# A change to a kernel

A Trainium2 kernel in raw Bass. Each change is traced through the code before it is run; then its result is given, and at the end why.

## The inputs

The reference program's inputs, by name, type and shape:

~~~text
x: float32 [128, 64, 256]
adj: float32 [64, 64]
L0_gnn_W1: float32 [512, 256]
L0_gnn_b1: float32 [512]
L0_gnn_g1: float32 [512]
L0_gnn_be1: float32 [512]
L0_gnn_W2: float32 [256, 512]
L0_gnn_b2: float32 [256]
L0_gnn_g2: float32 [256]
L0_gnn_be2: float32 [256]
L1_gnn_Wc: float32 [256, 256]
L1_gnn_bc: float32 [256]
L1_gnn_g1: float32 [256]
L1_gnn_be1: float32 [256]
L1_gnn_Wq: float32 [256, 256]
L1_gnn_Wk: float32 [256, 256]
L1_gnn_Wv: float32 [256, 256]
L1_gnn_Wo: float32 [256, 256]
L1_gnn_bo: float32 [256]
L1_gnn_g2: float32 [256]
L1_gnn_be2: float32 [256]
L1_gnn_W1: float32 [256, 512]
L1_gnn_b1: float32 [512]
L1_gnn_W2: float32 [512, 256]
L1_gnn_b2: float32 [256]
L1_gnn_g3: float32 [256]
L1_gnn_be3: float32 [256]
L2_gnn_Wg0: float32 [256, 256]
L2_gnn_bg0: float32 [256]
L2_gnn_Wg1: float32 [256, 256]
L2_gnn_bg1: float32 [256]
L2_gnn_Wih: float32 [4, 1024, 256]
L2_gnn_Whh: float32 [4, 1024, 256]
L2_gnn_bih: float32 [4, 1024]
L2_gnn_bhh: float32 [4, 1024]
L3_gnn_W: float32 [256, 256]
L3_gnn_a: float32 [512, 1]
~~~

## The kernel

This version passes the check below. Parts that the changes do not touch are left out, as marked.

~~~python
from contextlib import ExitStack
import concourse.bass as bass
from concourse import mybir
F32 = mybir.dt.float32
F16 = mybir.dt.float16
ALU = mybir.AluOpType
ACT = mybir.ActivationFunctionType
AX = mybir.AxisListType
P = 128
BATCH, NODES, DIM = 128, 64, 256
HID = 2 * DIM
HEADS = 4
# ... lines 13 to 15 left out
KT = DIM // P
HT = HID // P
TILE = 512
# ... lines 19 to 23 left out
BANKS = 4
EPS = 1e-5
WSCALE = 256.0
UNSCALE = 1.0 / WSCALE
SQUARES = 4
SQUARINGS = SQUARES * (ROUNDS - 1)
MASK_L1, MASK_L3 = 1.0e9, 1.0e30
# ... lines 31 to 38 left out
    at, place = 0, {}
# ... lines 40 to 43 left out
W_AT, W_COLS = weight_places()
# ... lines 45 to 51 left out
    at, place = 0, {}
# ... lines 53 to 92 left out
HALVES = 2
HALF = BLK // HALVES
HTOK = TILE // HALVES
HALF_BATCHES = HTOK // NODES
CELLS = [(1, 0, 0), (1, 0, HTOK // 2)]
CELLS += [(p, step, None) for p in range(2, SKIPS + 1) for step in range(p)]
NCELL = len(CELLS)
GATE_I, GATE_F, GATE_G, GATE_O = range(4)
# ... lines 101 to 121 left out
def build(nc, x, adj, adj_t, wpack, w3t, cols, rows, out):
    ctx = ExitStack()
    with ctx:
        def sb(name, shape, dt=F32):
            return ctx.enter_context(nc.sbuf_tensor(name, shape, dt))
        def sem(name):
            return ctx.enter_context(nc.semaphore(name))
        def sems(name):
            return [sem(f"{name}_{s}") for s in range(STREAMS)]
        w_hi = sb("w_hi", [P, W_COLS], F16)
        w_lo = sb("w_lo", [P, W_COLS], F16)
        col = sb("col", [P, C_COLS])
        row = sb("row", [P, len(ROWS), DIM])
        ident = sb("ident", [P, P])
        a_bd = sb("a_bd", [P, P])
# ... lines 137 to 146 stand in the diff
        setup = sb("setup", [P, 32])
        act_in = [sb(f"act_in_{s}", [P, KT, TILE]) for s in range(STREAMS)]
        xa = [sb(f"xa_{s}", [P, BLK, DIM]) for s in range(STREAMS)]
        t = [sb(f"t_{s}", [P, BLK, DIM]) for s in range(STREAMS)]
        x1 = [sb(f"x1_{s}", [P, BLK, DIM]) for s in range(STREAMS)]
        xb = [sb(f"xb_{s}", [P, BLK, DIM]) for s in range(STREAMS)]
        hl_a = [sb(f"hl_a_{s}", [P, 2, KT, TILE], F16) for s in range(STREAMS)]
        hl_b = [sb(f"hl_b_{s}", [P, 2, KT, TILE], F16) for s in range(STREAMS)]
        pool_mem = [sb(f"pool_mem_{s}", [P, 5 * KT * TILE]) for s in range(STREAMS)]
        stats = [sb(f"stats_{s}", [P, BLK, 6]) for s in range(STREAMS)]
# ... lines 157 to 168 left out
        ps = [ctx.enter_context(nc.psum_tensor(f"ps_{s}", [P, BANKS, 512], F32)) for s in range(STREAMS)]
# ... lines 170 to 186 left out
        def product(o, l, r, first, last):
            nc.tensor.matmul(o, l[0], r[0], start=first, stop=False, skip_group_check=True)
            nc.tensor.matmul(o, l[0], r[1], start=False, stop=False, skip_group_check=True)
            return nc.tensor.matmul(o, l[1], r[0], start=False, stop=last, skip_group_check=True)
# ... lines 191 to 212 left out
        with ExitStack() as pctx:
# ... lines 214 to 230 left out
            set_ok = psem("set_ok")
# ... lines 232 to 267 left out
            def _(sp):
                sp.wait_ge(zeroed, 2)
                for b in range(2):
                    d = slice(b * NODES, (b + 1) * NODES)
                    sp.dma_start(a_bd[d, d], adj).then_inc(adj_in, 16)
# ... lines 273 to 310 left out
            def _(pool):
                nc.gpsimd.memset(a_bd[:, :], 0.0).then_inc(zeroed, 1)
                nc.gpsimd.memset(at_bd[:, :], 0.0).then_inc(zeroed, 1)
                nc.gpsimd.memset(ident[:, :], 0.0).then_inc(ident_ok, 1)
# ... lines 315 to 319 left out
                nc.gpsimd.memset(gbias[:, :, :], 0.0)
                nc.gpsimd.affine_select(out=ident[:, :], in_=ident[:, :], compare_op=ALU.not_equal, fill=1.0, base=0,
                                        pattern=[[-1, P]], channel_multiplier=1).then_inc(ident_ok, 1)
                pool.wait_ge(step, 5)
# ... lines 324 to 347 stand in the diff
                    done += 1
                    pool.wait_ge(set_ok, done)
                one = slice(64, 65)
                nc.gpsimd.tensor_tensor(gbias[one, :, :], scaled_row[one, 2:4, :], gbias[one, :, :], ALU.subtract)                    .then_inc(set_ok, 1)
                pool.wait_ge(set_ok, done + 1)
                pool.wait_ge(bn_step, 2 * HT + 1)
                nc.gpsimd.tensor_tensor(small[:, 24:24 + HT], small[:, 16:16 + HT], nhalf[:, 0:HT], ALU.pow)\
                    .then_inc(bn_pow, 1)
            @block.scalar
            def _(act):
                act.wait_ge(ident_ok, 5)
                for s in range(STREAMS):
                    nc.scalar.activation(small[:, 40 + s:41 + s], ident[:, 0:1], ACT.Copy).then_inc(hid_out[s], 1)
                def unit_high(r, b):
                    act.wait_ge(w_in[b], r * 16 + 16)
                    nc.scalar.activation(w_hi[:, bass.ds(r * (STAGES * UNIT) + b * UNIT, UNIT)], stage[b], ACT.Copy,
                                         scale=WSCALE).then_inc(unit_hi, 1)
                def agg_high(s, n):
                    act.wait_ge(agg_ps[s], n)
                    nc.scalar.copy(by_batch(hl_a[s][:, 0, :, :]), aggregated(s)).then_inc(agg_hi[s], 1)
                def hid_bias(s, n):
                    act.wait_ge(hid_stored[s], n * 16 - 15)
                    act.wait_ge(hid_stats[s], n)
                    for m in range(HT):
                        act.wait_ge(hid_ps[s], n * HT - (HT - 1 - m))
                        nc.scalar.activation(hid[s][:, m, :], ps[s][:, hid_bank[s][m], :], ACT.Identity,
                                             bias=vec("b1", m), scale=UNSCALE).then_inc(hid_out[s], 1)
                unit_high(0, 0)
                act.wait_ge(step, 7)
                for j in range(HALF):
# ... lines 378 to 380 left out
                    nc.scalar.copy(sums[32:33, part], SUMS[32:33, :]).then_inc(rows_ok, 1)
# ... lines 382 to 448 left out
            def _(dve):
                for s in range(STREAMS):
                    nc.vector.memset(small[:, 42 + s:43 + s], 0.0).then_inc(hid_stats[s], 1)
                    nc.vector.memset(small[:, 44 + s:45 + s], 0.0).then_inc(hid_stored[s], 1)
                    nc.vector.memset(small[:, 46 + s:47 + s], 0.0).then_inc(h_in[0][s], 16)
                def unit_low(r, b):
                    part = bass.ds(r * (STAGES * UNIT) + b * UNIT, UNIT)
                    dve.wait_ge(unit_hi, r * STAGES + b + 1)
                    nc.vector.scalar_tensor_tensor(w_lo[:, part], stage[b], WSCALE, w_hi[:, part], ALU.mult,
                                                   ALU.subtract).then_inc(unit_lo, 1)
                dve.wait_ge(adj_in, 64)
                dve.wait_ge(ident_ok, 5)
                nc.vector.reduce_sum(rsum, a_bd[:, :], axis=AX.X).then_inc(step, 1)
# ... lines 462 to 465 left out
                nc.vector.scalar_tensor_tensor(deg, rsum, 1.0, csum, ALU.add, ALU.add).then_inc(step, 1)
                dve.wait_ge(step, 4)
                nc.vector.tensor_tensor(deg, deg, diag, ALU.subtract).then_inc(step, 1)
                dve.wait_ge(pow_ok, 1)
                nc.vector.tensor_tensor(junk_full, a_bd[:, :], ident[:, :], ALU.add).then_inc(sq_ready, 1)
                dve.wait_ge(sq_ready, 1)
                nc.vector.tensor_scalar(scaled, junk_full, dinv, None, ALU.mult).then_inc(step, 1)
                dve.wait_ge(gcn_ps, 1)
                nc.vector.tensor_scalar(gcn_t[:, :], GCN, dinv, None, ALU.mult).then_inc(step, 1)
                unit_low(0, 0)
                nc.vector.tensor_tensor(sym, a_bd[0:NODES, 0:NODES], at_bd[0:NODES, 0:NODES], ALU.add).then_inc(step, 1)
                dve.wait_ge(step, 8)
                nc.vector.tensor_scalar(sym, sym, 0.5, None, ALU.mult).then_inc(step, 1)
# ... lines 479 to 488 left out
                def square(j, which):
                    dve.wait_ge(sq_ps, j * 2 + which + 1)
                    if which == 0:
                        nc.vector.reciprocal(inv_tr, TR[0:NODES, :]).then_inc(inv_ok, 1)
                        dve.wait_ge(inv_ok, j + 1)
                        nc.vector.tensor_scalar(powr, SQ, inv_tr, None, ALU.mult).then_inc(sq_ready, 1)
# ... lines 495 to 538 left out
                nc.vector.tensor_scalar(small[:, 16:16 + HT], m_v[:, :, 1], EPS, None, ALU.add).then_inc(bn_step, 1)
                dve.wait_ge(bn_pow, 1)
                nc.vector.tensor_tensor(bn1[:, 0, :], vecs("g1"), small[:, 24:24 + HT], ALU.mult).then_inc(bn_step, 1)
                dve.wait_ge(bn_step, 2 * HT + 2)
                nc.vector.tensor_tensor(small[:, 32:32 + HT], m_v[:, :, 0], bn1[:, 0, :], ALU.mult).then_inc(bn_step, 1)
                dve.wait_ge(bn_step, 2 * HT + 3)
                nc.vector.tensor_tensor(bn1[:, 1, :], vecs("be1"), small[:, 32:32 + HT], ALU.subtract).then_inc(bn_step, 1)
        with ExitStack() as pctx:
# ... lines 547 to 552 left out
            set2_ok = sem("set2_ok")
            block = pctx.enter_context(nc.Block())
            @block.sync
            def _(sp):
                for done in used:
                    sp.sem_clear(done)
# ... lines 559 to 577 left out
            def _(act):
                def affine(s, r, i):
                    act.wait_ge(h_in[i][s], r * 16 + 16)
                    nc.scalar.activation(hid[i][s][:, 0, :], hid[i][s][:, 0, :], ACT.Identity, bias=bn1[:, 1, 0:1],
                                         scale=bn1[:, 0, 0:1]).then_inc(aff_act[s], 1)
# ... lines 583 to 591 left out
                def out_bias(s, n):
# ... lines 593 to 595 left out
                    for m in range(KT):
                        nc.scalar.activation(act_in[s][:, m, :], ps[s][:, m, :], ACT.Identity, bias=vec("b2", m),
                                             scale=UNSCALE).then_inc(o_out[s], 1)
                for s in range(STREAMS):
                    nc.scalar.activation(small[:, 40 + s:41 + s], ident[:, 0:1], ACT.Copy).then_inc(o_out[s], 1)
# ... lines 601 to 630 left out
            def _(dve):
                for s in range(STREAMS):
                    nc.vector.memset(small[:, 42 + s:43 + s], 0.0).then_inc(o_stats[s], 1)
                    nc.vector.memset(small[:, 44 + s:45 + s], 0.0).then_inc(o_stored[s], 1)
                    nc.vector.memset(small[:, 46 + s:47 + s], 0.0).then_inc(o_ps[s], 1)
                def affine(s, r, i):
                    dve.wait_ge(h_in[i][s], r * 16 + 16)
                    for m in range(1, HT):
                        nc.vector.tensor_scalar(hid[i][s][:, m, :], hid[i][s][:, m, :], bn1[:, 0, m:m + 1],
                                                bn1[:, 1, m:m + 1], ALU.mult, ALU.add).then_inc(aff_dve[s], 1)
# ... lines 641 to 672 left out
                    low(s, ROUNDS // 2 - 1, 1)
                    out_stat(s, ROUNDS - 2)
                out_stat(0, ROUNDS - 1)
                nc.vector.tensor_copy(lam_v, LAM).then_inc(set2_ok, 1)
                nc.vector.tensor_scalar(wa_f, WA, WSCALE, None, ALU.mult).then_inc(set2_ok, 1)
# ... lines 678 to 687 stand in the diff
                nc.vector.tensor_scalar(lam_c, lam_r, 2.0, None, ALU.mult).then_inc(set2_ok, 1)
                dve.wait_ge(set2_ok, 7)
                nc.vector.scalar_tensor_tensor(cheb_t[:, :], at_bd[:, :], lam_c, ident[:, :], ALU.mult, ALU.subtract)
                dve.wait_ge(o_stats[0], ROUNDS + 1)
                dve.wait_ge(o_stats[1], ROUNDS)
                for m in range(KT):
# ... lines 694 to 696 left out
                    nc.vector.bn_aggr(small[:, 2 * m:2 * m + 2], bnst2[:, m, :, :].rearrange("p t c -> p (t c)"))\
# ... lines 698 to 700 left out
                nc.vector.tensor_scalar(small[:, 16:16 + KT], m_v[:, :, 1], EPS, None, ALU.add).then_inc(bn_step, 1)
                dve.wait_ge(bn_pow, 1)
                nc.vector.tensor_tensor(bn2[:, 0, :], vecs("g2"), small[:, 24:24 + KT], ALU.mult).then_inc(bn_step, 1)
                dve.wait_ge(bn_step, 2 * KT + 2)
                nc.vector.tensor_tensor(small[:, 32:32 + KT], m_v[:, :, 0], bn2[:, 0, :], ALU.mult).then_inc(bn_step, 1)
                dve.wait_ge(bn_step, 2 * KT + 3)
                nc.vector.tensor_tensor(bn2[:, 1, :], vecs("be2"), small[:, 32:32 + KT], ALU.subtract).then_inc(bn_step, 1)
            @block.tensor
            def _(pe):
                def second(s, n):
                    pe.wait_ge(o_out[s], n * KT - KT + 1)
                    for k in range(HT):
                        pe.wait_ge(rel_lo[s], n * HT - (HT - 1 - k))
                        half = hl[s][k // KT]
# ... lines 715 to 723 left out
        with ExitStack() as pctx:
            def psems(name):
                return [pctx.enter_context(nc.semaphore(f"{name}_{s}")) for s in range(STREAMS)]
            class Signal:
                def __init__(self, name, order, ahead=0):
                    self.order = order.split()
                    self.ahead = ahead
                    self.sems = [[pctx.enter_context(nc.semaphore(f"{name}_{h}_{s}")) for h in range(HALVES)]
                                 for s in range(STREAMS)]
                def of(self, s, h):
                    return self.sems[s][h]
                def at(self, s, n, h, which):
                    each = len(self.order)
                    return self.sems[s][h], n * each + self.ahead * each - (each - 1 - self.order.index(which))
                def before(self, s, n, h, which):
                    each = len(self.order)
                    return self.sems[s][h], n * each - (each - 1 - self.order.index(which))
            x_in = x3_in
            begun = pctx.enter_context(nc.semaphore("mix_begun"))
            o_in, out_stored, y_ok = psems("o_in"), psems("out_stored"), psems("y_ok")
            NORMS = ["l0", "g1", "g2", "g3", "l1", "l2", "l3"]
            FEATS = ["xp", "x1", "o", "x2", "m0", "m1", "h1", "xc"]
            tok_ps = Signal("tok_ps", "y conv wo w2 gcn hf av")
            feat_ps = Signal("feat_ps", " ".join(FEATS))
# ... lines 748 to 754 stand in the diff
            gelu_hi = Signal("gelu_hi", "m0 m1 m2 m3")
            gat_ok = Signal("gat_ok", "logits exps out", ahead=1)
            ln_step = Signal("ln_step", " ".join(f"{j}.{part}" for j in NORMS for part in ("t", "stats", "mv")))
            ln_ve = Signal("ln_ve", " ".join(NORMS))
            ln_out = Signal("ln_out", "l0 l1 l2 l3.nmr")
            gained = Signal("gained", "g1.centred g1.scaled g2.centred g3.centred")
            x_ok = Signal("x_ok", "x1 x2")
            feat_lo = Signal("feat_lo", " ".join(FEATS))
            smax_ok = Signal("smax_ok", "masked least shifted sums inverse")
            gelu_lo = Signal("gelu_lo", "m01 m23")
            logit_ok = Signal("logit_ok", "parts lrelu masked inverse")
            banks_free = Signal("banks_free", "av")
            biased = Signal("biased", "x1 x2")
            pre_ok = Signal("pre_ok", "xa")
            prob_ok = Signal("prob_ok", "scaled")
            cell_ps = Signal("cell_ps", " ".join(f"{c}.{bank}" for c in range(NCELL) for bank in "ab"))
            cell_act = Signal("cell_act", " ".join(" ".join([f"{c}.ig"] + [f"{c}.f"] * (CELLS[c][1] > 0) + [f"{c}.o", f"{c}.tanh"] +
                                                            [f"pack{p}.{step}" for p in PACKS if PACK_AFTER.get(c) == p
                                                             for step in range(p)]) for c in range(NCELL)))
            cell_dve = Signal("cell_dve", " ".join(" ".join([f"{c}.ig", f"{c}.fc"] * (CELLS[c][1] > 0) + [f"{c}.c", f"{c}.h"] +
# ... lines 775 to 777 left out
            ln_rstd = Signal("ln_rstd", " ".join(NORMS))
            FEAT_DST = {"xp": hl_a, "x1": hl_b, "o": hl_a, "x2": hl_b, "m0": hl_a, "m1": hl_b, "h1": hl_a, "xc": hl_b}
            BANK_A, BANK_B = [1, 3], [0, 2]
# ... lines 781 to 792 left out
            def pack_views(s, h, p, step):
                w = HALF_BATCHES * (NODES // p)
                src = cell_tokens(state[s][h], CELLS.index((p, step, None)))
# ... lines 796 to 802 left out
            def tok(s, bank):
                return ps[s][:, bank, :].rearrange("p (b f) -> p b f", f=DIM)
            def fea(s, bank):
                return ps[s][:, bank, :].rearrange("p (k n) -> p k n", k=KT)
            def feat(s, h, which):
                if which in MIX_BANK:
                    first, second = MIX_BANK[which][h]
                    return ps[s][:, first:second + 1:second - first, 0:HTOK].rearrange("p c (k b n) -> p k b c n", k=KT, b=HALF)
                return fea(s, FEAT_BANK[which][h])
            def like_feat(buf, which):
                return buf.rearrange("p k (b c n) -> p k b c n", b=HALF, n=NODES) if which in MIX_BANK else buf
            def half_row(name):
                return row[:, ROWS.index(name), :].unsqueeze(1).broadcast_to([P, HALF, DIM])
            PAIRS = HEADS // 2
# ... lines 817 to 823 stand in the diff
                return buf[s][:, h * SETS:(h + 1) * SETS].unsqueeze(2).broadcast_to([P, SETS, NODES])
            mem = pool_mem
            part = [[m[:, h * 2560:(h + 1) * 2560] for h in range(HALVES)] for m in mem]
            def of_half(start, end, view, **sizes):
# ... lines 828 to 830 left out
            prob_tr = of_half(0, 512, "p (b h n) -> p b h n", b=HALF, h=HEADS // 2)
            vv = of_half(1024, 1536, "p (b d) -> p b d", b=HALF)
            prob = of_half(1536, 2048, "p (b h n) -> p b h n", b=HALF, h=HEADS // 2)
# ... lines 834 to 836 left out
            wh = of_half(0, 512, "p (b d) -> p b d", b=HALF)
            logit = of_half(512, 768, "p (b n) -> p b n", b=HALF)
            att = of_half(768, 1024, "p (b n) -> p b n", b=HALF)
            att_tr = of_half(1024, 1280, "p (b n) -> p b n", b=HALF)
# ... lines 841 to 844 left out
            cell_hl = [[m[:, 1792:2048].bitcast(F16).rearrange("p (c n) -> p c n", c=2) for m in halves] for halves in part]
            state = of_half(2048, 2560, "p (k n) -> p k n", k=KT)
            state_hl = FEAT_DST["h1"]
            pack_hl = {3: hl_b, 4: hl_a}
# ... lines 849 to 854 stand in the diff
            def step_of(name):
                base, _, h = name.partition(".")
                return base, int(h or 0)
            block = pctx.enter_context(nc.Block())
            @block.sync
            def _(sp):
# ... lines 861 to 866 left out
                def store(s, n, tile):
                    for h in range(HALVES):
                        sp.wait_ge(*gat_ok.at(s, n, h, "out"))
# ... lines 870 to 892 left out
            def _(pe):
# ... lines 894 to 913 left out
                def dense(s, h, src, first, name, bank, with_row=None, wait_k=None):
                    kts = src.shape[2]
                    for b in range(HALF):
                        for k in range(kts):
                            if b == 0 and wait_k:
                                wait_k(k)
                            a = first + b * P
                            mm = product(tok(s, bank)[:, b, :], (src[:, 0, k, a:a + P], src[:, 1, k, a:a + P]),
                                         weight(name, k, 0, DIM), k == 0, k == kts - 1 and with_row is None)
                        if with_row is not None:
                            mm = nc.tensor.matmul(tok(s, bank)[:, b, :], with_row[0], with_row[1], start=False, stop=True,
                                                  skip_group_check=True)
                    return mm
# ... lines 927 to 941 left out
                def conv(s, n, h):
                    pe.wait_ge(*feat_lo.at(s, n, h, "xp"))
                    dense(s, h, hl_a[s], h * HTOK, "wc", BANK_A[h]).then_inc(tok_ps.of(s, h), 1)
# ... lines 945 to 947 left out
                def value(s, n, h):
                    pe.wait_ge(*feat_lo.at(s, n, h, "x1"))
                    dense(s, h, hl_b[s], h * HTOK, "wv", BANK_A[h]).then_inc(qkv_ps.of(s, h), 1)
                def query(s, n, h):
                    for m in range(KT):
                        mm = rows_of(s, h, hl_b[s], "wq", m, fea(s, BANK_B[h])[:, m, :])
                    mm.then_inc(qkv_ps.of(s, h), 1)
                def key(s, n, h):
                    pe.wait_ge(*taken.at(s, n, h, "v"))
                    for m in range(KT):
                        mm = rows_of(s, h, hl_b[s], "wk", m, fea(s, BANK_A[h])[:, m, :])
                    mm.then_inc(qkv_ps.of(s, h), 1)
                def scores(s, n, h):
                    pe.wait_ge(*taken.at(s, n, h, "k"))
# ... lines 962 to 973 stand in the diff
                def turn_probs(s, n, h):
                    pe.wait_ge(*prob_ok.at(s, n, h, "scaled"))
                    for b in range(HALF):
                        for pair in range(PAIRS):
                            c = (b * PAIRS + pair) * P
                            mm = nc.tensor.transpose(ps[s][:, BANK_A[h], c:c + P], prob[s][h][:, b, pair, :], ident[:, :])
                    mm.then_inc(attn_ps.of(s, h), 1)
                def attend(s, n, h):
# ... lines 982 to 984 left out
                    for b in range(HALF):
                        for pair in range(PAIRS):
                            for odd in range(2):
                                for batch in range(BATCHES):
                                    d = slice(odd * HEAD_DIM, (odd + 1) * HEAD_DIM)
                                    k = slice(batch * NODES, (batch + 1) * NODES)
# ... lines 991 to 997 stand in the diff
                    pe.wait_ge(*feat_lo.at(s, n, h, "o"))
                    dense(s, h, hl_a[s], h * HTOK, "wo", BANK_B[h]).then_inc(tok_ps.of(s, h), 1)
                def turn_x2(s, n, h):
                    pe.wait_ge(*x_ok.at(s, n, h, "x2"))
                    turn(s, n, h, x1, "x2")
                def mlp_up(s, n, h):
                    pe.wait_ge(*feat_lo.at(s, n, h, "x2"))
                    for m in range(HT):
                        out = fea(s, (BANK_B, BANK_A)[m // KT][h])[:, m % KT, :]
# ... lines 1007 to 1009 left out
                def mlp_down(s, n, h):
# ... lines 1011 to 1013 left out
                    dense(s, h, gelu_hl[s][h], 0, "w2", BANK_B[h], wait_k=wait_k).then_inc(tok_ps.of(s, h), 1)
# ... lines 1015 to 1017 left out
                def gcn_first(s, n, h):
                    pe.wait_ge(*feat_lo.at(s, n, h, "m0"))
                    dense(s, h, hl_a[s], h * HTOK, "wg0", BANK_B[h], (sums[:, 0:P], gbias[:, 0, :])).then_inc(tok_ps.of(s, h), 1)
                def mix_h(s, n, h):
                    pe.wait_ge(*taken.at(s, n, h, "gcn"))
# ... lines 1023 to 1068 left out
                def turn_state(s, n, h):
                    pe.wait_ge(*cell_dve.at(s, n, h, f"{NCELL - 1}.h"))
                    pe.wait_ge(*cell_act.at(s, n, h, f"{NCELL - 1}.o"))
                    turn_back(s, n, h, state[s][h], BANK_A[h], "hf")
                def turn_xc(s, n, h):
                    pe.wait_ge(*ln_out.at(s, n, h, "l2"))
                    turn(s, n, h, xc, "xc")
                def gat_dense(s, n, h):
                    src = hl_b[s]
                    pe.wait_ge(*feat_lo.at(s, n, h, "xc"))
# ... lines 1079 to 1099 stand in the diff
                    for b in range(HALF):
                        mm = nc.tensor.matmul(tok(s, BANK_A[h])[:, b, :], att_tr[s][h][:, b, :], wh[s][h][:, b, :],
                                              start=True, stop=True)
                    mm.then_inc(tok_ps.of(s, h), 1)
                steps = {"turn_y": turn_y, "cheb": chebyshev, "conv": conv, "turn_x1": turn_x1, "q": query, "k": key,
# ... lines 1105 to 1107 left out
                         "gat": gat_dense, "gat_keys": gat_keys, "turn_att": turn_att, "gat_mix": gat_mix}
# ... lines 1109 to 1125 left out
            def _(act):
                def norm_y(s, n):
                    act.wait_ge(o_in[s], n * 16 - 15)
                    for m in range(KT):
                        nc.scalar.activation(act_in[s][:, m, :], act_in[s][:, m, :], ACT.Identity,
                                             bias=bn2[:, 1, m:m + 1], scale=bn2[:, 0, m:m + 1]).then_inc(y_ok[s], 1)
                def ln_apply(s, n, h):
                    act.wait_ge(*ln_out.at(s, n, h, "l3.nmr"))
                    for b in range(h * HALF, (h + 1) * HALF):
                        op = nc.scalar.activation(xb[s][:, b, :], t[s][:, b, :], ACT.Identity, bias=nmr[s][:, b:b + 1],
                                                  scale=rstd[s][:, b:b + 1])
                    op.then_inc(gat_ok.of(s, h), 1)
                def high(s, n, h, which):
                    src = feat(s, h, which)
                    act.wait_ge(*feat_ps.at(s, n, h, which))
                    if which == "h1":
                        nc.scalar.activation(h1_full(s, h), src, ACT.Relu, scale=2.0 * UNSCALE)
                        func, scale = ACT.Relu, 2.0 * UNSCALE
                    else:
                        func, scale = ACT.Copy, 1.0
                    nc.scalar.activation(like_feat(FEAT_DST[which][s][:, 0, :, tokens(h)], which), src, func, scale=scale)\
                        .then_inc(feat_hi.of(s, h), 1)
                def take_v(s, n, h):
                    act.wait_ge(*qkv_ps.at(s, n, h, "v"))
                    nc.scalar.activation(vv[s][h], tok(s, BANK_A[h]), ACT.Copy, scale=UNSCALE).then_inc(taken.of(s, h), 1)
                def take_q(s, n, h):
                    act.wait_ge(*qkv_ps.at(s, n, h, "q"))
                    nc.scalar.activation(q[s][h], fea(s, BANK_B[h]), ACT.Copy, scale=-UNSCALE * HEAD_DIM ** -0.5)\
                        .then_inc(taken.of(s, h), 1)
                def take_k(s, n, h):
                    act.wait_ge(*qkv_ps.at(s, n, h, "k"))
                    nc.scalar.activation(kk[s][h], fea(s, BANK_A[h]), ACT.Copy, scale=UNSCALE).then_inc(taken.of(s, h), 1)
                def exps(s, n, h):
                    act.wait_ge(*smax_ok.at(s, n, h, "shifted"))
                    nc.scalar.activation(probs_of(s, h), probs_of(s, h), ACT.Exp, scale=-1.0).then_inc(soft_ok.of(s, h), 1)
# ... lines 1161 to 1164 left out
                def gelus(s, n, h):
                    for m in range(HT):
                        src = fea(s, (BANK_B, BANK_A)[m // KT][h])[:, m % KT, :]
# ... lines 1168 to 1170 left out
                        nc.scalar.activation(gelu_hl[s][h][:, 0, m, :], src, ACT.Gelu, bias=vec("l1_b1", m),
                                             scale=UNSCALE).then_inc(gelu_hi.of(s, h), 1)
                def gcn_relu(s, n, h):
                    act.wait_ge(*tok_ps.at(s, n, h, "gcn"))
                    nc.scalar.activation(t[s][:, blocks(h), :], tok(s, BANK_B[h]), ACT.Relu, scale=UNSCALE)\
                        .then_inc(taken.of(s, h), 1)
                def gates_of(s, n, h, c):
# ... lines 1178 to 1181 left out
                    for bank, gs in gates_by_bank(c):
                        act.wait_ge(*cell_ps.at(s, n, h, f"{c}.{bank}"))
                        for g in gs:
                            for m in range(KT):
                                bias = ((p - 1) * 4 + g) * KT + m
                                op = nc.scalar.activation(gates[s][h][:, g, m * w:(m + 1) * w], gate_place(s, h, g, m, w),
                                                          ACT.Tanh, bias=lstm_b[:, bias:bias + 1],
                                                          scale=UNSCALE * (0.5 if g == GATE_G else 0.25))
                            if g != GATE_I:
                                op.then_inc(cell_act.of(s, h), 1)
                def tanh_c(s, n, h, c):
                    w = cell_width(c)
                    act.wait_ge(*cell_dve.at(s, n, h, f"{c}.c"))
                    nc.scalar.activation(cell_t[s][h][:, 0:KT * w], cell_c[s][h][:, 0:KT * w], ACT.Tanh, scale=0.5)\
                        .then_inc(cell_act.of(s, h), 1)
                def pack_high(s, n, h, p):
                    act.wait_ge(*cell_dve.at(s, n, h, f"{CELLS.index((p, 0, None)) - 1}.h"))
                    for step in range(p):
                        src, hi, _ = pack_views(s, h, p, step)
                        nc.scalar.copy(hi, src).then_inc(cell_act.of(s, h), 1)
# ... lines 1202 to 1213 stand in the diff
                        i = h * HALF * HEADS + b
                        op = nc.scalar.activation(att[s][h][:, b, :], att[s][h][:, b, :], ACT.Exp, bias=smin[s][:, i:i + 1],
                                                  scale=-1.0, accum_out=ssum[s][:, i:i + 1])
# ... lines 1217 to 1223 stand in the diff
                    if base == "norm_y":
                        norm_y(s, n)
                    elif base == "v":
                        take_v(s, n, h)
                    elif base == "q":
# ... lines 1229 to 1231 left out
                    elif base == "exps":
# ... lines 1233 to 1282 left out
            def _(dve):
                for s in range(STREAMS):
                    for h in range(HALVES):
                        nc.vector.memset(small[:, 40 + 2 * s + h:41 + 2 * s + h], 0.0).then_inc(banks_free.of(s, h), 1)
                        nc.vector.memset(small[:, 48 + 2 * s + h:49 + 2 * s + h], 0.0).then_inc(gat_ok.of(s, h), len(gat_ok.order))
                    nc.vector.memset(small[:, 44 + s:45 + s], 0.0).then_inc(out_stored[s], 1)
                    nc.vector.memset(small[:, 52 + s:53 + s], 0.0).then_inc(o_in[s], 1)
# ... lines 1290 to 1315 left out
                def ln_scale(s, h, shift, dst):
                    for b in range(HALF):
                        at_b = h * HALF + b
# ... lines 1319 to 1321 left out
                def ln_shift(s, n, h):
                    dve.wait_ge(*ln_rstd.at(s, n, h, "l3"))
                    nc.vector.scalar_tensor_tensor(nmr[s][:, blocks(h)], mv[s][:, blocks(h), 0], -1.0, rstd[s][:, blocks(h)],
                                                   ALU.mult, ALU.mult).then_inc(ln_out.of(s, h), 1)
                def add_y(s, n, h):
                    dve.wait_ge(x_in[s], n * 16)
                    dve.wait_ge(*gat_ok.before(s, n, h, "out"))
# ... lines 1329 to 1331 left out
                def low(s, n, h, which):
                    dve.wait_ge(*feat_hi.at(s, n, h, which))
                    hi, lo = (like_feat(FEAT_DST[which][s][:, c, :, tokens(h)], which) for c in range(2))
                    src = h1_full(s, h) if which == "h1" else feat(s, h, which)
                    nc.vector.tensor_tensor(lo, src, hi, ALU.subtract).then_inc(feat_lo.of(s, h), 1)
                    if which in RESIDUAL_BIAS:
                        add_bias(s, n, h, which)
                def add_bias(s, n, h, which):
                    nc.vector.tensor_tensor(x1[s][:, blocks(h), :], x1[s][:, blocks(h), :], half_row(RESIDUAL_BIAS[which]),
                                            ALU.add).then_inc(biased.of(s, h), 1)
                def conv_bias(s, n, h):
                    dve.wait_ge(*tok_ps.at(s, n, h, "conv"))
                    ln(s, n, h, "g1", nc.vector.scalar_tensor_tensor(t[s][:, blocks(h), :], tok(s, BANK_A[h]), UNSCALE,
                                                                     half_row("bc"), ALU.mult, ALU.add))
                def make_x1(s, n, h):
                    ln_centre(s, n, h, "g1")
                    ln_scale(s, h, half_row("be1"), t).then_inc(gained.of(s, h), 1)
                    dve.wait_ge(*gained.at(s, n, h, "g1.scaled"))
                    nc.vector.scalar_tensor_tensor(x1[s][:, blocks(h), :], t[s][:, blocks(h), :], 0.0, xa[s][:, blocks(h), :],
                                                   ALU.max, ALU.add).then_inc(x_ok.of(s, h), 1)
# ... lines 1352 to 1358 stand in the diff
                    dve.wait_ge(*smax_ok.at(s, n, h, "least"))
                    nc.vector.tensor_tensor(p, p, by_set(smin, s, h), ALU.subtract).then_inc(smax_ok.of(s, h), 1)
                def invert_sums(s, n, h):
                    p = probs_of(s, h)
                    i = slice(h * SETS, (h + 1) * SETS)
                    dve.wait_ge(*soft_ok.at(s, n, h, "exps"))
# ... lines 1365 to 1367 left out
                    dve.wait_ge(*smax_ok.at(s, n, h, "inverse"))
                    nc.vector.tensor_tensor(p, p, by_set(ssum, s, h), ALU.mult).then_inc(prob_ok.of(s, h), 1)
# ... lines 1370 to 1377 left out
                def gelu_low(s, n, h):
                    for pair in range(HT // 2):
                        two = slice(2 * pair, 2 * pair + 2)
                        dve.wait_ge(*gelu_hi.at(s, n, h, f"m{2 * pair + 1}"))
                        nc.vector.tensor_tensor(gelu_hl[s][h][:, 1, two, :], gelu[s][h][:, two, :], gelu_hl[s][h][:, 0, two, :],
                                                ALU.subtract).then_inc(gelu_lo.of(s, h), 1)
# ... lines 1384 to 1397 left out
                def cell_sum(s, n, h, c):
# ... lines 1399 to 1403 left out
                    nc.vector.scalar_tensor_tensor(cc if first else g[GATE_I], g[GATE_I], 1.0, g[GATE_G], ALU.add,
                                                   ALU.mult).then_inc(cell_dve.of(s, h), 1)
                    if not first:
                        dve.wait_ge(*cell_act.at(s, n, h, f"{c}.f"))
                        nc.vector.scalar_tensor_tensor(cc, g[GATE_F], 1.0, cc, ALU.add, ALU.mult).then_inc(cell_dve.of(s, h), 1)
                        dve.wait_ge(*cell_dve.at(s, n, h, f"{c}.fc"))
                        nc.vector.scalar_tensor_tensor(cc, cc, 0.5, g[GATE_I], ALU.mult, ALU.add).then_inc(cell_dve.of(s, h), 1)
                def cell_out(s, n, h, c):
                    w = cell_width(c)
                    o, th = gates[s][h][:, GATE_O, 0:KT * w], cell_t[s][h][:, 0:KT * w]
                    if is_last_step(c):
                        to, hi, lo = (cell_tokens(x, c) for x in
                                      (state[s][h], state_hl[s][:, 0, :, tokens(h)], state_hl[s][:, 1, :, tokens(h)]))
                        o, th = (like_cell(x.rearrange("q (k w) -> q k w", k=KT), c) for x in (o, th))
                    else:
                        to, hi, lo = cell_h[s][h][:, 0:KT * w], cell_hl[s][h][:, 0, 0:KT * w], cell_hl[s][h][:, 1, 0:KT * w]
                    dve.wait_ge(*cell_act.at(s, n, h, f"{c}.tanh"))
                    nc.vector.scalar_tensor_tensor(to, o, 1.0, th, ALU.add, ALU.mult).then_inc(cell_dve.of(s, h), 1)
                    if c in SPLIT:
                        dve.wait_ge(*cell_dve.at(s, n, h, f"{c}.h"))
                        nc.vector.tensor_copy(hi, to).then_inc(cell_dve.of(s, h), 1)
                        dve.wait_ge(*cell_dve.at(s, n, h, f"{c}.hi"))
                        nc.vector.tensor_tensor(lo, to, hi, ALU.subtract).then_inc(cell_dve.of(s, h), 1)
                def pack_low(s, n, h, p):
                    for step in range(p):
                        src, hi, lo = pack_views(s, h, p, step)
                        dve.wait_ge(*cell_act.at(s, n, h, f"pack{p}.{step}"))
                        nc.vector.tensor_tensor(lo, src, hi, ALU.subtract).then_inc(cell_dve.of(s, h), 1)
                def add_state(s, n, h):
                    dve.wait_ge(*tok_ps.at(s, n, h, "hf"))
                    ln(s, n, h, "l2", nc.vector.scalar_tensor_tensor(t[s][:, blocks(h), :], tok(s, BANK_A[h]), 0.5,
# ... lines 1435 to 1442 stand in the diff
                    nc.vector.scalar_tensor_tensor(logit[s][h], logit[s][h], 0.2, logit[s][h], ALU.mult, ALU.min)\
                        .then_inc(logit_ok.of(s, h), 1)
                    dve.wait_ge(*logit_ok.at(s, n, h, "lrelu"))
                    for b in range(HALF):
                        i = h * HALF * HEADS + b
                        op = nc.vector.tensor_tensor_reduce(att[s][h][:, b, :], logit[s][h][:, b, :], mask3[:, :], 1.0, 3.0e38,
                                                            ALU.add, ALU.min, smin[s][:, i:i + 1])
                    op.then_inc(logit_ok.of(s, h), 1)
                def gat_sums(s, n, h):
                    i = h * HALF * HEADS
                    dve.wait_ge(*gat_ok.at(s, n, h, "exps"))
                    nc.vector.reciprocal(ssum[s][:, i:i + HALF], ssum[s][:, i:i + HALF]).then_inc(logit_ok.of(s, h), 1)
                def add_gat(s, n, h):
                    dve.wait_ge(*logit_ok.at(s, n, h, "inverse"))
# ... lines 1457 to 1462 left out
                    nc.vector.memset(small[:, 40 + 2 * s + h:41 + 2 * s + h], 0.0).then_inc(banks_free.of(s, h), 1)
                def run(name, s, n):
# ... lines 1465 to 1495 left out
                        cell_out(s, n, h, int(base[3:]))
                    elif base.startswith("pack"):
                        pack_low(s, n, h, int(base[4:]))
                    elif base == "turn_state":
                        add_state(s, n, h)
                    elif base == "norm_l2":
                        ln_apply(s, n, h, "l2", xc)
                    elif base == "gat":
                        gat_parts(s, n, h)
                    elif base == "gat_keys":
                        gat_logits(s, n, h)
                    elif base == "gat_exps":
                        gat_sums(s, n, h)
                    elif base == "gat_mix":
                        add_gat(s, n, h)
                    elif base == "norm_l3":
# ... lines 1512 to 1558 left out
~~~

## The check

Each version is built for the chip and then run in the instruction-level simulator with its race detector on. The run must end, and the outputs must be finite and agree with the reference within bounds. A version can fail by a data race, a semaphore race, a deadlock, NaN or inf, wrong values, a read of memory that it has not written, or a refusal by the build. The simulator fills memory that was never written with NaN and refuses most reads of bytes that still belong to an earlier tile.

## Change 1, to the kernel above

~~~diff
--- before.py
+++ after.py
@@ -137,10 +137,10 @@
         at_bd = sb("at_bd", [P, P])
         gcn_t = sb("gcn_t", [P, P])
         cheb_t = sb("cheb_t", [P, P])
-        mask1 = sb("mask1", [P, NODES])
+        mask1 = sb("mask1", [P, P])
         mask3 = sb("mask3", [P, P])
         lstm_b = sb("lstm_b", [P, SKIPS * GATES // P])
-        wa = sb("wa", [P, 2, KT, 2], F16)
+        w3a = sb("w3a", [P, 2, KT, DIM + 2], F16)
         bn1 = sb("bn1", [P, 2, HT])
         bn2 = sb("bn2", [P, 2, KT])
         small = sb("small", [P, 64])
@@ -324,24 +324,28 @@
                 nc.gpsimd.tensor_tensor(dinv, deg, nhalf[:, 0:1], ALU.pow).then_inc(pow_ok, 1)
                 pool.wait_ge(adj_in, 64)
                 nc.gpsimd.tensor_scalar(mask3[:, :], a_bd[:, :], 0.0, MASK_L3, ALU.is_equal, ALU.mult).then_inc(set_ok, 1)
+                done = 1
                 for b in range(P // NODES):
-                    pool.wait_ge(set_ok, b + 1)
                     d = slice(b * NODES, (b + 1) * NODES)
-                    nc.gpsimd.tensor_scalar(mask1[d, :], a_bd[d, d], 0.0, MASK_L1, ALU.is_le, ALU.mult).then_inc(set_ok, 1)
-                pool.wait_ge(set_ok, 3)
+                    for twice in range(2):
+                        pool.wait_ge(set_ok, done)
+                        nc.gpsimd.tensor_scalar(mask1[d, twice * NODES:(twice + 1) * NODES], a_bd[d, d], 0.0, MASK_L1,
+                                                ALU.is_le, ALU.mult).then_inc(set_ok, 1)
+                        done += 1
+                pool.wait_ge(set_ok, done)
                 pool.wait_ge(vec_in, 32)
                 nc.gpsimd.tensor_tensor(lstm_b[:, :], vecs("bih"), vecs("bhh"), ALU.add).then_inc(set_ok, 1)
-                pool.wait_ge(set_ok, 4)
+                pool.wait_ge(set_ok, done + 1)
                 for g in (GATE_I, GATE_F, GATE_O):
                     part = lstm_b[:, :].rearrange("p (w g k) -> p w g k", g=4, k=KT)[:, :, g, :]
                     half = nc.gpsimd.tensor_scalar(part, part, 0.5, None, ALU.mult)
                 half.then_inc(set_ok, 1)
-                pool.wait_ge(set_ok, 5)
+                pool.wait_ge(set_ok, done + 2)
                 pool.wait_ge(row_in, 16)
                 g0 = ROWS.index("bg0")
                 nc.gpsimd.tensor_scalar(scaled_row[:, 2:4, :], row[:, g0:g0 + 2, :], WSCALE, None, ALU.mult).then_inc(set_ok, 1)
-                pool.wait_ge(set_ok, 6)
-                done = 6
+                done += 3
+                pool.wait_ge(set_ok, done)
                 for p in (0, 32, 64):
                     one = slice(p, p + 1)
                     nc.gpsimd.tensor_copy(gbias[one, :, :], scaled_row[one, 2:4, :]).then_inc(set_ok, 1)
@@ -678,10 +682,13 @@
                 dve.wait_ge(set2_ok, 2)
                 nc.vector.reciprocal(lam_r, lam_v[:, 1:2]).then_inc(set2_ok, 1)
                 wa_by_k = wa_f.rearrange("p (j k) -> p k j", j=2)
-                nc.vector.tensor_copy(wa[:, 0, :, :], wa_by_k).then_inc(set2_ok, 1)
+                nc.vector.tensor_copy(w3a[:, 0, :, DIM:DIM + 2], wa_by_k).then_inc(set2_ok, 1)
                 dve.wait_ge(set2_ok, 4)
                 nc.vector.tensor_scalar(lam_c, lam_v[:, 0:1], lam_r, 1e-8, ALU.mult, ALU.add).then_inc(set2_ok, 1)
-                nc.vector.tensor_tensor(wa[:, 1, :, :], wa_by_k, wa[:, 0, :, :], ALU.subtract)
+                nc.vector.tensor_tensor(w3a[:, 1, :, DIM:DIM + 2], wa_by_k, w3a[:, 0, :, DIM:DIM + 2], ALU.subtract)
+                for half, of in enumerate((w_hi, w_lo)):
+                    nc.vector.tensor_copy(w3a[:, half, :, 0:DIM], of[:, W_AT["w3"][0]:W_AT["w3"][0] + KT * DIM]
+                                          .rearrange("p (k d) -> p k d", k=KT))
                 dve.wait_ge(set2_ok, 5)
                 nc.vector.reciprocal(lam_r, lam_c).then_inc(set2_ok, 1)
                 dve.wait_ge(set2_ok, 6)
@@ -748,7 +755,7 @@
             qkv_ps = Signal("qkv_ps", "v q k")
             attn_ps = Signal("attn_ps", "scores probs")
             up_ps = Signal("up_ps", "m01 m23")
-            gat_ps = Signal("gat_ps", "parts wh keys att")
+            gat_ps = Signal("gat_ps", "wh keys att")
             feat_hi = Signal("feat_hi", " ".join(FEATS))
             taken = Signal("taken", "v q k gcn wh att")
             soft_ok = Signal("soft_ok", "exps probs")
@@ -817,7 +824,7 @@
             BATCHES = P // NODES
             SETS = HALF * PAIRS * BATCHES
             def scores_of(s, h):
-                return ps[s][:, BANK_B[h], :].rearrange("p (j k) -> p j k", j=SETS)
+                return ps[s][:, 2 * h:2 * h + PAIRS, 0:HTOK].rearrange("p q (b k) -> p b q k", b=HALF)
             def probs_of(s, h):
                 return prob[s][h].rearrange("p b c j -> p (b c j)").rearrange("p (j k) -> p j k", j=SETS)
             def by_set(buf, s, h):
@@ -849,6 +856,8 @@
             def part_of(s, h, b, of_key):
                 at = 8 + ((s * HALVES + h) * HALF + b) * 2 + of_key
                 return small[:, at:at + 1]
+            def gat_bank(s, h, b):
+                return ps[s][:, 2 * h + b, :]
             xc = x1
             def h1_full(s, h):
                 return x1[s][:, blocks(h), :].rearrange("p b d -> p (b d)").rearrange("p (k n) -> p k n", k=KT)
@@ -962,12 +971,13 @@
                     pe.sem_inc(begun, 1)
                     to = scores_of(s, h)
                     for b in range(HALF):
-                        for pair in range(PAIRS):
-                            for batch in range(BATCHES):
-                                at_b = b * P + batch * NODES
+                        for batch in range(BATCHES):
+                            at_b = b * P + batch * NODES
+                            for pair in range(PAIRS):
                                 for odd in range(2):
                                     d = slice(odd * HEAD_DIM, (odd + 1) * HEAD_DIM)
-                                    mm = nc.tensor.matmul(to[d, (b * PAIRS + pair) * BATCHES + batch, :],
+                                    half = slice((odd ^ pair) * NODES, ((odd ^ pair) + 1) * NODES)
+                                    mm = nc.tensor.matmul(to[half, b, pair, batch * NODES:(batch + 1) * NODES],
                                                           q[s][h][d, pair, at_b:at_b + NODES],
                                                           kk[s][h][d, pair, at_b:at_b + NODES], start=True, stop=True)
                     mm.then_inc(attn_ps.of(s, h), 1)
@@ -991,7 +1001,7 @@
                                     c, head = (pair * HALF + b) * NODES, 2 * pair + odd
                                     mm = nc.tensor.matmul(ps[s][d, banks[batch], c:c + NODES],
                                                           vv[s][h][k, b, head * HEAD_DIM:(head + 1) * HEAD_DIM],
-                                                          prob_tr[s][h][k, b, pair, odd * NODES:(odd + 1) * NODES],
+                                                          prob_tr[s][h][k, b, pair, (odd ^ pair) * NODES:((odd ^ pair) + 1) * NODES],
                                                           start=True, stop=True)
                     mm.then_inc(feat_ps.of(s, h), 1)
                 def attn_out(s, n, h):
@@ -1079,21 +1089,19 @@
                     for b in range(HALF):
                         a = h * HTOK + b * P
                         for k in range(KT):
-                            mm = product(ps[s][:, BANK_B[h], HTOK + 2 * b:HTOK + 2 * b + 2],
-                                         (src[:, 0, k, a:a + P], src[:, 1, k, a:a + P]),
-                                         (wa[:, 0, k, :], wa[:, 1, k, :]), k == 0, k == KT - 1)
+                            mm = product(gat_bank(s, h, b)[:, 0:DIM + 2], (src[:, 0, k, a:a + P], src[:, 1, k, a:a + P]),
+                                         (w3a[:, 0, k, :], w3a[:, 1, k, :]), k == 0, k == KT - 1)
                     mm.then_inc(gat_ps.of(s, h), 1)
-                    dense(s, h, src, h * HTOK, "w3", BANK_A[h]).then_inc(gat_ps.of(s, h), 1)
                 def gat_keys(s, n, h):
                     pe.wait_ge(*logit_ok.at(s, n, h, "parts"))
                     for b in range(HALF):
-                        mm = nc.tensor.transpose(ps[s][:, BANK_B[h], b * P:(b + 1) * P],
+                        mm = nc.tensor.transpose(gat_bank(s, h, b)[:, TILE - P:TILE],
                                                  part_of(s, h, b, 1).broadcast_to([P, P]), ident[:, :])
                     mm.then_inc(gat_ps.of(s, h), 1)
                 def turn_att(s, n, h):
                     pe.wait_ge(*gat_ok.at(s, n, h, "exps"))
                     for b in range(HALF):
-                        mm = nc.tensor.transpose(ps[s][:, BANK_B[h], b * P:(b + 1) * P], att[s][h][:, b, :], ident[:, :])
+                        mm = nc.tensor.transpose(gat_bank(s, h, b)[:, TILE - P:TILE], att[s][h][:, b, :], ident[:, :])
                     mm.then_inc(gat_ps.of(s, h), 1)
                 def gat_mix(s, n, h):
                     pe.wait_ge(*taken.at(s, n, h, "att"))
@@ -1202,12 +1210,12 @@
                 def gat_logits(s, n, h):
                     act.wait_ge(*gat_ps.at(s, n, h, "keys"))
                     for b in range(HALF):
-                        op = nc.scalar.activation(logit[s][h][:, b, :], ps[s][:, BANK_B[h], b * P:(b + 1) * P], ACT.Identity,
+                        op = nc.scalar.activation(logit[s][h][:, b, :], gat_bank(s, h, b)[:, TILE - P:TILE], ACT.Identity,
                                                   bias=part_of(s, h, b, 0))
                     op.then_inc(gat_ok.of(s, h), 1)
                 def take_wh(s, n, h):
                     act.wait_ge(*gat_ps.at(s, n, h, "wh"))
-                    nc.scalar.activation(wh[s][h], tok(s, BANK_A[h]), ACT.Copy, scale=UNSCALE).then_inc(taken.of(s, h), 1)
+                    nc.scalar.activation(wh[s][h], ps[s][:, 2 * h:2 * h + HALF, 0:DIM], ACT.Copy, scale=UNSCALE).then_inc(taken.of(s, h), 1)
                 def gat_exps(s, n, h):
                     act.wait_ge(*logit_ok.at(s, n, h, "masked"))
                     for b in range(HALF):
@@ -1217,7 +1225,7 @@
                     op.then_inc(gat_ok.of(s, h), 1)
                 def take_att(s, n, h):
                     act.wait_ge(*gat_ps.at(s, n, h, "att"))
-                    nc.scalar.copy(att_tr[s][h], ps[s][:, BANK_B[h], 0:HTOK].rearrange("p (b n) -> p b n", b=HALF))\
+                    nc.scalar.copy(att_tr[s][h], ps[s][:, 2 * h:2 * h + HALF, TILE - P:TILE])\
                         .then_inc(taken.of(s, h), 1)
                 def run(name, s, n):
                     base, h = step_of(name)
@@ -1352,7 +1360,8 @@
                 def mask_scores(s, n, h):
                     p = probs_of(s, h)
                     dve.wait_ge(*attn_ps.at(s, n, h, "scores"))
-                    nc.vector.tensor_tensor(p, scores_of(s, h), mask1[:, :].unsqueeze(1).broadcast_to([P, SETS, NODES]), ALU.add)\
+                    nc.vector.tensor_tensor(prob[s][h], scores_of(s, h),
+                                            mask1[:, :].unsqueeze(1).unsqueeze(1).broadcast_to([P, HALF, PAIRS, P]), ALU.add)\
                         .then_inc(smax_ok.of(s, h), 1)
                     dve.wait_ge(*smax_ok.at(s, n, h, "masked"))
                     nc.vector.tensor_reduce(smin[s][:, h * SETS:(h + 1) * SETS], p, AX.X, ALU.min).then_inc(smax_ok.of(s, h), 1)
@@ -1435,8 +1444,9 @@
                                                                      xb[s][:, blocks(h), :], ALU.mult, ALU.add))
                 def gat_parts(s, n, h):
                     at = 8 + (s * HALVES + h) * HALF * 2
-                    dve.wait_ge(*gat_ps.at(s, n, h, "parts"))
-                    nc.vector.tensor_scalar(small[:, at:at + 2 * HALF], ps[s][:, BANK_B[h], HTOK:HTOK + 2 * HALF], -UNSCALE, None,
+                    dve.wait_ge(*gat_ps.at(s, n, h, "wh"))
+                    nc.vector.tensor_scalar(small[:, at:at + 2 * HALF].rearrange("p (b c) -> p b c", b=HALF),
+                                            ps[s][:, 2 * h:2 * h + HALF, DIM:DIM + 2], -UNSCALE, None,
                                             ALU.mult).then_inc(logit_ok.of(s, h), 1)
                 def gat_logits(s, n, h):
                     dve.wait_ge(*gat_ok.at(s, n, h, "logits"))
~~~

### Trace

1. Hunks in order.
- Allocation: `mask1` goes from [P,64] to [P,128]; `wa` becomes `w3a` [P,2,2,258] fp16.
- Pool setup: four mask1 writes instead of two, with `set_ok` counts through `done`.
- DVE phase 2: WA columns go to `w3a[..., 256:258]`, and two copies from `w_hi`/`w_lo` fill 0:256.
- `gat_ps` loses "parts".
- `scores_of` spans banks 2h and 2h+1, and `gat_bank` is new.
- `scores` places outputs in half `odd ^ pair`; `attend` reads columns the same way.
- GAT: fused product of 258 columns into bank 2h+b; keys and att transposes go to columns 384:512.
- ACT readers `gat_logits`, `take_wh` and `take_att`, and DVE readers `mask_scores` and `gat_parts`, follow.

2. Space. mask1 adds 256 B and w3a takes 2064 B against 16 B, so growth is 2304 B per partition. W_COLS and the stage buffers are left out, so no total can be formed.

3. `set_ok` counts. mask3 makes 1. The four trips wait 1, 2, 3, 4 and raise to 2, 3, 4, 5, with `done` ending at 5. The wait for 5 follows, and lstm_b makes 6. The wait is `done + 1` = 6, then the last halving makes 7. The wait is `done + 2` = 7, then scaled_row makes 8. `done += 3` gives 8, and the wait for 8 is met. The gbias loop goes on to 11 and the final subtract to 12, matching `done + 1`. No deadlock. Any absolute wait on `set_ok` by another engine would be in left-out lines.

4. mask1 contents. Partitions 0:64 get columns 0:64 and 64:128 from `a_bd[0:64,0:64]`; partitions 64:128 get both from `a_bd[64:128,64:128]`. All 128x128 are written, on the partitions they are read from.

5. w3a on DVE. `set2_ok` counts are lam_v 1, wa_f 2, lam_r 3, w3a copy 4. The subtract reads w3a's high pair behind `dve.wait_ge(set2_ok, 4)`. The two new copies write 0:256 of each k, disjoint from 256:258, and nothing later in that block reads w3a. They carry no increment, but neither the `set2_ok` wait for 5 (lam_c) nor its later total of 7 depends on them: lam_r makes 6, lam_c's scaling 7. The readers are in the third phase's PE, a different `Block`. Do w_hi and w_lo hold w3 by then? `unit_high`/`unit_low` write them in the first block; the list of their later trips is left out. W_AT's tuple layout is also left out; `KT * DIM` columns viewed as k, d agree with `weight(name, k, 0, DIM)` if it is k-major. Scale agrees: `wa_f` is multiplied by WSCALE as the weights are.

6. scores geometry. HTOK=256 and HALF=2, so `to` is [P, b, q, 128] with strides 128, 512, 1. For b=0, batch=0: pair 0 odd 0 uses rows 0:64 to partitions 0:64 of bank 2h; pair 0 odd 1 uses rows 64:128 to partitions 64:128, same bank; pair 1 odd 0 uses rows 0:64 to partitions 64:128 of bank 2h+1; pair 1 odd 1 uses rows 64:128 to partitions 0:64. The last trip, b=1, batch=1, reaches columns 192:256. All read cells are written. Could two row tiles meet in one bank and quadrant, which the Trainium skill's PSUM page names as a collision? Bank 2h lower always has row tile 0 and upper row tile 64; bank 2h+1 has the reverse. Each bank × quadrant keeps one row tile.

7. Is bank 2h+1 free at scores? K was written in BANK_A[h]=2h+1 and `scores` waits `taken.at(..., "k")`. ACT is a strict FIFO, with q taken before k in the signal order, so bank 2h is read too. `turn_probs` rewrites 2h+1 only behind `prob_ok`, which follows DVE's mask read. Free at both ends.

8. Mask operand legality. The scores AP has three free dimensions; the mask has zero strides; prob is contiguous. Only one input is in PSUM. The existing `low` has five-dimensional views for MIX_BANK features that reduce to three free dimensions in the PSUM operand. The output order b, pair, batch, key is exactly what `probs_of` divides into 8 sets of 64, so smin and ssum stay aligned.

9. Values through the transpose. prob row half is `odd ^ pair`, column is batch*64+key. Transposed, partition is batch*64+key and column is (odd^pair)*64+query. `attend` reads rows k and columns `(odd ^ pair) * NODES`. For pair 1, odd 0 that is columns 64:128, where head 2 was placed. Consistent; pair 0 is unchanged.

10. GAT product. b=0 goes to bank 2h, b=1 to 2h+1, columns 0:258, below 512. Moving and stationary are both fp16. Start is at k=0 per bank, so one group per bank at a time. The `feat_lo` "xc" wait covers ACT's and DVE's reads of the xc bank, since `low` waits `feat_hi`. One increment follows, and keys and att bring gat_ps to three per round, equal to its order length. The DVE waiter now names "wh", so no printed wait on `gat_ps` names "parts".

11. Bank sharing in GAT. `gat_parts` (DVE) reads banks 2h, 2h+1 at 256:258 after "wh". `take_wh` (ACT) reads the same banks at 0:256 after the same "wh". The Trainium skill's PSUM page says even two reads from different engines on one bank × quadrant collide. Formerly parts lay in bank 2h and wh in 2h+1. Also `gat_keys` writes 384:512 in both banks behind `logit_ok` "parts" only. Is anything ordering `take_wh`? Its own wait does not.

12. The order then depends on ACT's queue. If `gat_logits` is issued before `take_wh`, its wait on gat_ps "keys" implies DVE's parts read and the PE transposes are done; ACT then reads alone. The next PE write there, `turn_att`, waits gat_ok "exps", issued after wh if the definition order (logits, wh, exps, att) holds. If `take_wh` is issued at step "gat", both overlaps are real. The ACT dispatch for these steps is left out (lines 1233 on), so this stays open. The definition order puts wh behind logits, which favours the safe case.

13. Data survival if wh is read late. Transposes clear written bits of the bank, not data, and touch only 384:512; columns 0:258 stay intact. `gat_mix` writes bank 2h+1 at 0:512 behind `taken` "att", which follows wh in ACT's FIFO, the logits read and the att read. No overwrite.

14. View shapes. wh is [P,2,256] against banks 2h:2h+2, 0:256; att_tr is [P,2,128] against 384:512; small is [P,2,2] against [P,2,2], columns 8 to 23 over all s, h, b, filled as b then of_key, matching `part_of`. All agree.

15. Weighing. Counts, layouts and the head permutation close. The riskiest access is `take_wh` in the banks shared with `gat_parts` and `gat_keys`; it would be closed by `act.wait_ge(*gat_ps.at(s, n, h, "keys"))` ahead of it in ACT's queue, an order suggested but not printed. Space and the w3 offset are lesser unknowns. The forecast is a pass, with a PSUM bank conflict as the main alternative.

Verdict before the run: it passes the check (chance of passing: 69 in 100).

### Result

The version failed with a data race.

~~~text
PsumBankConflict: PSUM bank conflict (core 0): Activation READ(ps_0) and the earlier DVE READ(ps_0) both use PSUM bank 2, partitions 0-31, and nothing orders them: the earlier instruction is DVE instruction #764 and engine Activation is only synchronized with DVE instructions through #756.
Prior Instruction I-43383 : DVE TensorScalarPtr wait:S[gat_ps_1_0]>=1 out=[dt.float32@small_set+12:[[64, 128], [1, 4]]] in=[dt.float32@ps_0_set+1280:[[2048, 128], [512, 2], [1, 2]], -0.00390625] op0=AluOpType.mult reverse0=False op1=AluOpType.bypass reverse1=False apply_transpose=False is_tensor_scalar_addr=False is_scalar_tensor_tensor=False is_tensor_tensor_scan=False negate_second_output=False  update:S[logit_ok_1_0]++1
Current Instruction I-36695 : ACT Activation wait:S[gat_ps_1_0]>=1 out=[dt.float32@pool_mem_0_set+2560:[[5120, 128], [1, 512]]] in=[dt.float32@ps_0_set+1024:[[2048, 128], [512, 2], [1, 256]], 0, 0.00390625, 0] func=ActivationFunctionType.Copy  update:S[taken_1_0]++1
~~~

## Trying a fix

Step 11 found this fault. `gat_parts` (DVE #764) and `take_wh` (ACT) both wait only for `gat_ps_1_0` >= 1 and read bank 2. With the banks and engines kept, a repair must order the two readers with each other, and `gat_keys` with both; making `gat_parts` wait for `taken` "wh" does so, through "parts".

~~~diff
--- before.py
+++ after.py
@@ -1446,4 +1446,5 @@
                     at = 8 + (s * HALVES + h) * HALF * 2
                     dve.wait_ge(*gat_ps.at(s, n, h, "wh"))
+                    dve.wait_ge(*taken.at(s, n, h, "wh"))
                     nc.vector.tensor_scalar(small[:, at:at + 2 * HALF].rearrange("p (b c) -> p b c", b=HALF),
                                             ps[s][:, 2 * h:2 * h + HALF, DIM:DIM + 2], -UNSCALE, None,
~~~

The order becomes product, `take_wh`, `gat_parts`, `gat_keys`, so neither overlap remains. The message shows `take_wh` ahead of `gat_logits`, whose "keys" wait would have covered DVE #764; the new wait therefore does not close that cycle. The later `taken` "att" increment follows the wait through keys. The main risk is a deadlock if the unprinted ACT dispatch issues `take_wh` later than step "gat"; a hidden fault in space or the w3 copy is less likely. Chance of passing: 85 in 100.

The patched version passed the check.

The run confirms that one wait closes both overlaps: `take_wh` against `gat_parts`, and, through "parts", against `gat_keys`. It also shows that the wait makes no deadlock here; the patched version was not run on a chip. The fused product and its layout stay. What is given up is an early "parts", now held behind ACT's copy. Making `take_wh` wait for `logit_ok` "parts" and `gat_keys` for `taken` "wh" is an untested alternative.

## Why change 1 failed

The deciding rule is the Trainium skill's PSUM page: two engines that access one bank and quadrant at the same time collide, reads included, even at disjoint columns. Before the change `BANK_B[h]` held the parts and `BANK_A[h]` the `wh` result, so the two readers needed no mutual order. The page measured a hardware error and mostly wrong data for colliding readers, so a chip would likely be harmed, since one semaphore releases both; not run.

The trace in hindsight. Step 11 had the pair, the banks and the rule. Step 12 then went wrong: "The definition order puts wh behind logits, which favours the safe case". The order of `def` lines was taken for the order on ACT's queue, without any ground. The printed code leans the other way: `gat_ps` was "parts wh keys att", `gat_dense` raises "wh" a PE step before "keys", and `take_wh` waits for `gat_ps` "wh" alone, exactly as `gat_parts` does. Two waits on the same count should have set the forecast at a failure. The message bears this out, as a `take_wh` queued behind "keys" would have been synchronized past the parts read.

Step 11 also named a second fault: `gat_keys` writing both banks behind `logit_ok` "parts" alone while ACT may still read. It was likely real in the failing version, which was not run to that point. In the patched version "parts" itself comes after the `wh` read. The counts of steps 2, 3 and 5 hold.

To carry over. When a change packs results that two engines evacuate into the same PSUM bank and quadrants, check that the two reads are ordered with each other, and every later write there with both; never infer a queue's order from the order of function definitions.
